# Attention inner loop: per-group delays of the probability-times-value matmuls, and the drain and store slots derived from them

A Trainium2 kernel in raw Bass, reviewed for correctness before it was run.

## The reference

~~~python
import numpy as np
import jax
import jax.numpy as jnp
def _softmax(x, axis=-1):
    return jax.nn.softmax(x, axis=axis)
def _gelu(x):
    return jax.nn.gelu(x, approximate=True)
def _silu(x):
    return jax.nn.silu(x)
def _sigmoid(x):
    return jax.nn.sigmoid(x)
def _layernorm(x, axis=-1, eps=1e-05):
    m = jnp.mean(x, axis=axis, keepdims=True)
    v = jnp.var(x, axis=axis, keepdims=True)
    return (x - m) / jnp.sqrt(v + eps)
def _scatter_add(tgt, idx, src, axis=0):
    return tgt.at[idx].add(src)
def _segment_sum(src, seg, n):
    return jax.ops.segment_sum(src, seg, n)
kernel_name = 'mk_adaln_ffn_d1_seqx_r2_6d4edf'
def setup_inputs(seed: int=0):
    np.random.seed(seed)
    _w = jnp.asarray
    def _rec_inputs():
        import jax
        import jax.numpy as jnp
        _rk = jax.random.key(seed)
        x = -0.0002928 + 1 * jax.random.normal(jax.random.fold_in(_rk, 1), (2, 2048, 512), jnp.float32)
        _lenS = 2048 - jax.random.randint(jax.random.fold_in(_rk, 7), (2,), 0, max(1, 2048 // 4) + 1, jnp.int32)
        _lenS2 = 2048 - jax.random.randint(jax.random.fold_in(_rk, 8), (2,), 0, max(1, 2048 // 4) + 1, jnp.int32)
        cond_64 = -0.0184271 + 1.00439 * jax.random.normal(jax.random.fold_in(_rk, 12), (2, 64), jnp.float32)
        _validS = jnp.arange(2048)[None, :] < _lenS[:, None]
        _validS2 = jnp.arange(2048)[None, :] < _lenS2[:, None]
        _causal = jnp.tril(jnp.ones((2048, 2048), dtype=bool))
        mask_BxS_bf1 = jnp.ones((2, 2048), dtype=bool)
        return (x, cond_64, mask_BxS_bf1)
    x, cond_64, mask_BxS_bf1 = _rec_inputs()
    def _L0_cond_setup():
        import jax, jax.numpy as jnp
        import numpy as np
        DIM = 512
        HEADS = 16
        DIM_HEAD = 64
        SCALE = 8.0
        def ln(x, g, eps=1e-05):
            mean = x.mean(axis=-1, keepdims=True)
            var = ((x - mean) ** 2).mean(axis=-1, keepdims=True)
            return (x - mean) * jax.lax.rsqrt(var + eps) * g
        def l2norm(t):
            n = jnp.maximum(jnp.linalg.norm(t, axis=-1, keepdims=True), 1e-12)
            return t / n
        def rel_pos_bias(n, w0, b0, g0, w1, b1, g1, w2, b2, dtype):
            pos = jnp.arange(-n + 1, n, dtype=dtype)[:, None]
            h = jax.nn.silu(ln(pos @ w0 + b0, g0))
            h = jax.nn.silu(ln(h @ w1 + b1, g1))
            h = h @ w2 + b2
            i = jnp.arange(n)
            idx = i[:, None] - i[None, :] + n - 1
            bias = h[idx]
            return jnp.transpose(bias, (2, 0, 1))
        key = jax.random.key(seed)
        ks = jax.random.split(key, 16)
        b, n = (2, 1024)
        inner = HEADS * DIM_HEAD
        s = 0.02
        return {'x': jax.random.normal(ks[0], (b, n, DIM), jnp.float32), 'mask': jnp.ones((b, n), dtype=bool), 'g_norm': jnp.ones((DIM,), jnp.float32), 'Wq': jax.random.normal(ks[1], (DIM, inner), jnp.float32) * s, 'Wkv': jax.random.normal(ks[2], (DIM, 2 * DIM_HEAD), jnp.float32) * s, 'q_scale': jnp.ones((DIM_HEAD,), jnp.float32), 'k_scale': jnp.ones((DIM_HEAD,), jnp.float32), 'null_kv': jax.random.normal(ks[3], (2, DIM_HEAD), jnp.float32), 'null_attn_bias': jax.random.normal(ks[4], (HEADS,), jnp.float32), 'w0': jax.random.normal(ks[5], (1, DIM), jnp.float32) * s, 'b0': jnp.zeros((DIM,), jnp.float32), 'g0': jnp.ones((DIM,), jnp.float32), 'w1': jax.random.normal(ks[6], (DIM, DIM), jnp.float32) * s, 'b1': jnp.zeros((DIM,), jnp.float32), 'g1': jnp.ones((DIM,), jnp.float32), 'w2': jax.random.normal(ks[7], (DIM, HEADS), jnp.float32) * s, 'b2': jnp.zeros((HEADS,), jnp.float32), 'Wout': jax.random.normal(ks[8], (inner, DIM), jnp.float32) * s, 'g_out': jnp.ones((DIM,), jnp.float32)}
    _L0_cond_all = _L0_cond_setup()
    _L0_cond_in = {k: v for k, v in _L0_cond_all.items() if k in ('g_norm', 'Wq', 'Wkv', 'q_scale', 'k_scale', 'null_attn_bias', 'w0', 'b0', 'g0', 'w1', 'b1', 'g1', 'w2', 'b2', 'Wout', 'g_out')}
    del _L0_cond_all
    def _L0_ffn_setup():
        import jax, jax.numpy as jnp
        import numpy as np
        IN_F = 512
        OUT_F = 512
        B, S = (8, 2048)
        def _pack_ternary(tern):
            enc = (tern + 1.0).astype(jnp.int32).reshape(-1)
            return (enc[0::4] | enc[1::4] << 2 | enc[2::4] << 4 | enc[3::4] << 6).astype(jnp.int32)
        key = jax.random.key(seed)
        kx, kw = jax.random.split(key)
        x = jax.random.normal(kx, (B, S, IN_F), dtype=jnp.float32)
        w = jax.random.normal(kw, (OUT_F, IN_F), dtype=jnp.float32) * 0.02
        scale = jnp.maximum(jnp.mean(jnp.abs(w)), 1e-05)
        wn = w / scale
        tern = jnp.sign(wn) * (jnp.abs(wn) > 0.5).astype(jnp.float32)
        packed = _pack_ternary(tern)
        bias = jnp.zeros((OUT_F,), dtype=jnp.float32)
        return {'x': x, 'packed_weight': packed, 'weight_scale': scale.reshape(1), 'bias': bias}
    _L0_ffn_all = _L0_ffn_setup()
    _L0_ffn_in = {k: v for k, v in _L0_ffn_all.items() if k in ('packed_weight', 'weight_scale', 'bias')}
    del _L0_ffn_all
    return {'x': x, 'cond_64': cond_64, 'mask_BxS_bf1': mask_BxS_bf1, 'L0_cond_g_norm': _L0_cond_in['g_norm'], 'L0_cond_Wq': _L0_cond_in['Wq'], 'L0_cond_Wkv': _L0_cond_in['Wkv'], 'L0_cond_q_scale': _L0_cond_in['q_scale'], 'L0_cond_k_scale': _L0_cond_in['k_scale'], 'L0_cond_null_attn_bias': _L0_cond_in['null_attn_bias'], 'L0_cond_w0': _L0_cond_in['w0'], 'L0_cond_b0': _L0_cond_in['b0'], 'L0_cond_g0': _L0_cond_in['g0'], 'L0_cond_w1': _L0_cond_in['w1'], 'L0_cond_b1': _L0_cond_in['b1'], 'L0_cond_g1': _L0_cond_in['g1'], 'L0_cond_w2': _L0_cond_in['w2'], 'L0_cond_b2': _L0_cond_in['b2'], 'L0_cond_Wout': _L0_cond_in['Wout'], 'L0_cond_g_out': _L0_cond_in['g_out'], 'L0_ffn_packed_weight': _L0_ffn_in['packed_weight'], 'L0_ffn_weight_scale': _L0_ffn_in['weight_scale'], 'L0_ffn_bias': _L0_ffn_in['bias']}
def reference(x, cond_64, mask_BxS_bf1, L0_cond_g_norm, L0_cond_Wq, L0_cond_Wkv, L0_cond_q_scale, L0_cond_k_scale, L0_cond_null_attn_bias, L0_cond_w0, L0_cond_b0, L0_cond_g0, L0_cond_w1, L0_cond_b1, L0_cond_g1, L0_cond_w2, L0_cond_b2, L0_cond_Wout, L0_cond_g_out, L0_ffn_packed_weight, L0_ffn_weight_scale, L0_ffn_bias):
    import jax
    import jax.numpy as jnp
    def _L0_cond_ref(x, mask, g_norm, Wq, Wkv, q_scale, k_scale, null_kv, null_attn_bias, w0, b0, g0, w1, b1, g1, w2, b2, Wout, g_out):
        import jax, jax.numpy as jnp
        import numpy as np
        DIM = 512
        HEADS = 16
        DIM_HEAD = 64
        SCALE = 8.0
        def ln(x, g, eps=1e-05):
            mean = x.mean(axis=-1, keepdims=True)
            var = ((x - mean) ** 2).mean(axis=-1, keepdims=True)
            return (x - mean) * jax.lax.rsqrt(var + eps) * g
        def l2norm(t):
            n = jnp.maximum(jnp.linalg.norm(t, axis=-1, keepdims=True), 1e-12)
            return t / n
        def rel_pos_bias(n, w0, b0, g0, w1, b1, g1, w2, b2, dtype):
            pos = jnp.arange(-n + 1, n, dtype=dtype)[:, None]
            h = jax.nn.silu(ln(pos @ w0 + b0, g0))
            h = jax.nn.silu(ln(h @ w1 + b1, g1))
            h = h @ w2 + b2
            i = jnp.arange(n)
            idx = i[:, None] - i[None, :] + n - 1
            bias = h[idx]
            return jnp.transpose(bias, (2, 0, 1))
        b, n, _ = x.shape
        xn = ln(x, g_norm)
        q = (xn @ Wq).reshape(b, n, HEADS, DIM_HEAD).transpose(0, 2, 1, 3)
        kv = xn @ Wkv
        k, v = (kv[..., :DIM_HEAD], kv[..., DIM_HEAD:])
        nk = jnp.broadcast_to(null_kv[0], (b, 1, DIM_HEAD))
        nv = jnp.broadcast_to(null_kv[1], (b, 1, DIM_HEAD))
        k = jnp.concatenate([nk, k], axis=1)
        v = jnp.concatenate([nv, v], axis=1)
        q = l2norm(q) * q_scale
        k = l2norm(k) * k_scale
        sim = jnp.einsum('bhid,bjd->bhij', q, k) * SCALE
        bias = rel_pos_bias(n, w0, b0, g0, w1, b1, g1, w2, b2, q.dtype)
        null_bias = jnp.broadcast_to(null_attn_bias[:, None, None], (HEADS, n, 1))
        attn_bias = jnp.concatenate([null_bias, bias], axis=-1)
        sim = sim + attn_bias
        neg = -jnp.finfo(sim.dtype).max
        causal = jnp.triu(jnp.ones((n, n + 1), dtype=bool), k=2)
        sim = jnp.where(causal, neg, sim)
        m = jnp.pad(mask, ((0, 0), (1, 0)), constant_values=True)[:, None, None, :]
        sim = jnp.where(m, sim, neg)
        attn = jax.nn.softmax(sim, axis=-1)
        out = jnp.einsum('bhij,bjd->bhid', attn, v)
        out = out.transpose(0, 2, 1, 3).reshape(b, n, HEADS * DIM_HEAD)
        return ln(out @ Wout, g_out)
    def _L0_ffn_ref(x, packed_weight, weight_scale, bias):
        import jax, jax.numpy as jnp
        import numpy as np
        IN_F = 512
        OUT_F = 512
        B, S = (8, 2048)
        def _pack_ternary(tern):
            enc = (tern + 1.0).astype(jnp.int32).reshape(-1)
            return (enc[0::4] | enc[1::4] << 2 | enc[2::4] << 4 | enc[3::4] << 6).astype(jnp.int32)
        n = OUT_F * IN_F
        shifts = jnp.array([0, 2, 4, 6], dtype=jnp.int32)
        enc = (packed_weight[None, :] >> shifts[:, None] & 3).reshape(-1)[:n]
        w = (enc.astype(jnp.float32) - 1.0).reshape(OUT_F, IN_F) * weight_scale
        act_scale = 127.0 / jnp.maximum(jnp.max(jnp.abs(x), axis=-1, keepdims=True), 1e-05)
        x_dq = jnp.clip(jnp.round(x * act_scale), -128.0, 127.0) / act_scale
        return jnp.einsum('bsi,oi->bso', x_dq, w) + bias
    x = x + _L0_ffn_ref(_L0_cond_ref(x, mask_BxS_bf1, L0_cond_g_norm, L0_cond_Wq, L0_cond_Wkv, L0_cond_q_scale, L0_cond_k_scale, cond_64, L0_cond_null_attn_bias, L0_cond_w0, L0_cond_b0, L0_cond_g0, L0_cond_w1, L0_cond_b1, L0_cond_g1, L0_cond_w2, L0_cond_b2, L0_cond_Wout, L0_cond_g_out), L0_ffn_packed_weight, L0_ffn_weight_scale, L0_ffn_bias)
    return x
_drawn_inputs = setup_inputs
def setup_inputs(seed=0):
    import zlib
    import numpy as np
    out = dict(_drawn_inputs(seed))
    spreads = {'L0_cond_g_norm': (1.0, 0.2),
     'L0_cond_q_scale': (1.0, 0.2),
     'L0_cond_k_scale': (1.0, 0.2),
     'L0_cond_b0': (0.0, 0.8),
     'L0_cond_g0': (1.0, 0.6),
     'L0_cond_b1': (0.0, 0.8),
     'L0_cond_g1': (1.0, 0.6),
     'L0_cond_b2': (0.0, 2.0),
     'L0_cond_g_out': (1.0, 0.2),
     'L0_ffn_bias': (0.0, 0.1)}
    factors = {'L0_cond_w0': 5.042, 'L0_cond_w1': 3.894, 'L0_cond_w2': 4.883}
    for name, (base, spread) in spreads.items():
        noise = np.random.default_rng([zlib.crc32(name.encode()), seed]).standard_normal(out[name].shape)
        drawn = base * np.exp(spread * noise) if base else spread * noise
        out[name] = jnp.asarray(drawn.astype(out[name].dtype))
    for name, factor in factors.items():
        out[name] = (out[name] * factor).astype(out[name].dtype)
    return out
~~~

## The kernel before

This version passed the check below.

Parts that the change does not touch are left out, as marked.

~~~python
from contextlib import ExitStack
import concourse.bass as bass
from concourse import mybir
from concourse.alu_op_type import AluOpType as ALU
F32 = mybir.dt.float32
F16 = mybir.dt.float16
BF16 = mybir.dt.bfloat16
I32 = mybir.dt.int32
U8 = mybir.dt.uint8
ACT = mybir.ActivationFunctionType
AX = mybir.AxisListType
P = 128
B = 2
S = 2048
D = 512
H = 16
DH = 64
KC = D // P
NT = S // P
NB = S // 512
QKW = H * DH + DH
V0 = QKW + H
PROJ = V0 + DH
REST = PROJ - H * DH
VW = DH + 1
VS = 2 * DH + 1
EPS = 1e-5
WSCALE = 64.0
UNIT = 64.0
SCORE = 8.0 / UNIT ** 2
HEADROOM = 15.0
MASKED = -30000.0
LEAD = 256
TABW = LEAD + S
TW = S
NEARER = (0, 1, 5, 9)
ROUND = 1.5 * 2.0 ** 23
HALVED = 0.5 / UNIT
LEAST = (1e-12 * WSCALE * HALVED) ** 2
HP = H // 2
BLOCKS = tuple(reversed(range(NB)))
UNITS = [(i, j) for i in BLOCKS for j in range(4 * i + 4)]
NU = len(UNITS)
RING = 10
LRING = 8
WORK = 16928
OUT_AT = 4096
LATE_AT = 12288
LAG = 6
JOIN = 15
Q_BANK = (0, 2)
REST_BANK = 4
PASSES = ((0, 0), (0, 1), (1, 0))
WHOLE_KEYS = (3,)
WHOLE = tuple(k for k, (i, j) in enumerate(UNITS) if j in WHOLE_KEYS and j < 4 * i)
POOL_LOW = tuple(k for k in range(NU) if k not in WHOLE)
SUMS = 3
SUM_TILES = (range(0, 3), range(3, 6), range(6, 8))
LATE = (0, 0, 1)
NULLS = {UNITS.index((i, 4 * i + 1)): i for i in BLOCKS}
DRAINS = {UNITS.index((i, 4 * i + 1 + q)) + LAG + LATE[q] + 1: (i, q) for i in BLOCKS for q in range(3)}
STORES = {UNITS.index((i, 4 * i + 3)) + LAG + LATE[2] + 2: i for i in BLOCKS}
def unit(k):
    i, j = UNITS[k]
    return i, j, P * max(0, j - 4 * i)
def turn(i):
    return NB - 1 - i
def sum_bank(i, q):
    return 4 + (SUMS * turn(i) + q) % 4
def since(eng, semaphore, count):
    if count > 0:
        eng.wait_ge(semaphore, count)
def steps(*phases):
    for s in range(max(at + NT + max(lag for _, lag in stages) for at, stages in phases)):
        for at, stages in phases:
            for stage, lag in stages:
                t = s - at - lag
                if 0 <= t < NT:
                    stage(t, t % 2)
def build(nc, x, cond, mask, g_norm, Wq, Wkv, q_scale, k_scale, null_bias, w0, b0, g0, w1, b1, g1,
          w2, b2, Wout, g_out, packed, w_scale, f_bias, out):
    table = nc.dram_tensor("bias_table", (H, TABW), F32, kind="Internal").ap()
    with ExitStack() as ctx:
        def sb(name, shape, dt):
            return ctx.enter_context(nc.sbuf_tensor(name, shape, dt))
        def sem(name):
            return ctx.enter_context(nc.semaphore(name))
        ps = ctx.enter_context(nc.psum_tensor("ps", [P, 8, 512], F32))
        ident = sb("ident", [P, P], F32)
        ident16 = sb("ident16", [P, P], F16)
        identb = sb("identb", [P, P], BF16)
        flip = sb("flip", [P, P], F32)
        flip16 = sb("flip16", [P, P], F16)
        pos = sb("pos", [P, NT], F32)
        ones_h = sb("ones_h", [H, P], F32)
        minus_half = sb("minus_half", [P, H + 1], F32)
        wq = sb("wq", [P, 2, KC, H * DH], F16)
        w_rest = sb("w_rest", [P, 2, KC, REST], F16)
        wout = sb("wout", [P, 2, 2 * KC, D], F16)
        gn = sb("gn", [P, KC], F32)
        gn_w = sb("gn_w", [P, KC], F32)
        ternT = sb("ternT", [P, KC, D], BF16)
        gout_b = sb("gout_b", [P, D], F32)
        fbias_b = sb("fbias_b", [P, D], F32)
        dequant = sb("dequant", [P, 1], F32)
        qs_b = sb("qs_b", [P, DH], F32)
        qk_scale = sb("qk_scale", [P, DH], F32)
        null_v = sb("null_v", [P, VW], F32)
        null_shift = sb("null_shift", [P, H], F32)
        mask8 = sb("mask8", [P, B * NT], U8)
        maskf = sb("maskf", [P, B * NT], F32)
        mask_r = sb("mask_r", [P, B * NT], F32)
        qo = sb("qo", [P, H, S // 2], F32)
        qT = qo[:, :, :].bitcast(F16)
        o_all = qo[:, :, :].rearrange("p h (t d) -> p h t d", d=DH)
        kT = sb("kT", [P, 2, S], F16)
        vals = sb("vals", [P, NT, VS], F16)
        vals_w = sb("vals_w", [P, len(WHOLE_KEYS), VW], F32)
        p_null = sb("p_null", [P, NT, H], F32)
        tab = sb("tab", [P, 2, TW], F32)
        work = sb("work", [P, WORK], F32)
        cursor = [0]
        def carve(region, *shape):
            n = 1
            for s in shape:
                n *= s
            a = region[:, cursor[0]:cursor[0] + n]
            cursor[0] += n
            if len(shape) == 2:
                return a.rearrange("p (a b) -> p a b", a=shape[0])
            if len(shape) == 3:
                return a.rearrange("p (a b c) -> p a b c", a=shape[0], b=shape[1])
            return a
        flat_tab = tab[:, :, :].rearrange("p e c -> p (e c)")
        cursor[0] = 0
        x_re = carve(flat_tab, 2, D)
        x_in = carve(flat_tab, 2, D)
        xn = x_in
        xhl = carve(flat_tab, 2, D).bitcast(F16).rearrange("p u (a n) -> p u a n", a=2)
        xT = carve(flat_tab, 2, KC * P).bitcast(F16).rearrange("p u (a c r) -> p u a c r", a=2, r=P)
        cursor[0] = 0
        rest = carve(work, 2, REST)
        sq = carve(work, QKW)
        kn = carve(work, 2, DH)
        khl = carve(work, 2, 2 * DH).bitcast(F16).rearrange("p a (f w) -> p a f w", w=DH)
        assert cursor[0] <= OUT_AT
        cursor[0] = LATE_AT
        qn = carve(work, 2, H * DH)
        qhl = carve(work, 2, H * DH).bitcast(F16).rearrange("p a (h w) -> p a h w", w=P)
        assert cursor[0] <= WORK
        def q_part(u, low):
            first = qhl[:, u, 0, 0:1]
            return bass.AP(first.tensor, first.offset + (DH if low else 0),
                           [first.ap[0], [2 * P, HP], [DH if low else 3 * DH, 2], [1, DH]])
        cursor[0] = 0
        probs = carve(work, RING, 1024).rearrange("p r (e c) -> p r e c", e=2)
        low = carve(work, LRING, 512).bitcast(F16).rearrange("p r (e c) -> p r e c", e=2)
        high = probs.bitcast(BF16).rearrange("p r e (c two) -> p r e c two", two=2)[:, :, :, :, 1]
        assert NU % RING == 0 and NU % LRING == 0
        null_tmp = carve(work, 2, 8 * VW).rearrange("p u (t d) -> p u t d", t=8)
        o_part = carve(work, 8, VW)
        o_sum = carve(work, 2, 8 * DH).rearrange("p u (t d) -> p u t d", t=8)
        assert cursor[0] <= WORK
        stats = sb("stats", [P, 2, 6], F32)
        mv = sb("mv", [P, 2, 2], F32)
        ve = sb("ve", [P, 2, 1], F32)
        rstd = sb("rstd", [P, 2, 1], F32)
        ss = sb("ss", [P, 2, H + 1], F32)
        root = sb("root", [P, 2, H + 1], F32)
        least = sb("least", [P, H + 1], F32)
        near = sb("near", [P, H + 1], F32)
        quot = sb("quot", [P, H + 1], F32)
        twice = sb("twice", [P, H + 1], F32)
        rinv = sb("rinv", [P, 2, H + 1], F32)
        rec = sb("rec", [P, 2, 8], F32)
        cursor[0] = OUT_AT
        o_hl = carve(work, 2, H * DH).bitcast(F16).rearrange("p u (a n) -> p u a n", a=2)
        oT = carve(work, 2, H * DH).bitcast(F16).rearrange("p u (a c r) -> p u a c r", a=2, r=P)
        y = carve(work, 2, D)
        xb = carve(work, 2, D)
        yq = carve(work, 2, D // 2).bitcast(BF16)
        yT = carve(work, 2, D // 2).bitcast(BF16).rearrange("p u (c r) -> p u c r", c=KC)
        o_fin = carve(work, 2, D)
        assert cursor[0] <= LATE_AT
        amax = sb("amax", [P, 1], F32)
        amx = sb("amx", [P, 2, 1], F32)
        arec = sb("arec", [P, 1], F32)
        ascale = sb("ascale", [P, 1], F32)
        rowscale = sb("rowscale", [P, NT], F32)
        flat = qo[:, :, :].rearrange("p h s -> p (h s)")
        cursor[0] = 0
        w1_sb = carve(flat, KC, D)
        w2_sb = carve(flat, KC, H)
        w0_b, b0_b, g0_b, b1_b, g1_b = (carve(flat, D) for _ in range(5))
        hid_e = carve(flat, 2, 2, D + 1)
        hid = hid_e[:, :, :, 0:D]
        hid_q = carve(flat, 2, D // 2 + 1).bitcast(BF16)
        hid_g = carve(flat, 2, 2, D)
        hid_s = carve(flat, 2, 2, D)
        hidT = carve(flat, 2, 2, D).rearrange("p l u (c r) -> p l u c r", c=KC)
        nk_b, nk_w, nk_n = (carve(flat, DH) for _ in range(3))
        assert cursor[0] <= H * S // 2
        cursor[0] = 0
        wq_in = carve(work, KC * H * DH)
        wout_in = [carve(work, KC * D) for _ in range(2)]
        null_prod = carve(work, H * DH)
        wkv_in = carve(work, KC, 2 * DH)
        w_null = carve(work, NT * H // KC)
        cursor[0] = LATE_AT - TABW
        bias_t = carve(work, TABW)[0:H, :]
        packed_sb = carve(work, D).bitcast(I32)
        tern_i = carve(work, KC, D).bitcast(I32)
        tern = carve(work, KC, D // 2).bitcast(BF16)
        w_gained = carve(work, KC, REST)
        assert cursor[0] <= WORK
        v_mean = sb("v_mean", [P, 3], F32)
        w_mean = sb("w_mean", [P, KC], F32)
        m_var = sb("m_var", [P, 2, 2, 1], F32)
        m_rstd = sb("m_rstd", [P, 2, 2, 1], F32)
        b2_c = sb("b2_c", [H, 1], F32)
        nb_c = sb("nb_c", [H, 1], F32)
        nb_b = sb("nb_b", [P, H], F32)
        ws_b = sb("ws_b", [P, 1], F32)
        qk_abs = sb("qk_abs", [P, 1], F32)
        bmaxs = sb("bmaxs", [H, NT], F32)
        bmax = sb("bmax", [H, 1], F32)
        bmax2 = sb("bmax2", [H, 1], F32)
        shift = sb("shift", [H, 1], F32)
        diag = sb("diag", [H, H], F32)
        nk_ss = sb("nk_ss", [P, 1], F32)
        nk_sm = sb("nk_sm", [P, 1], F32)
        nk_r = sb("nk_r", [P, 1], F32)
        ld_in, ld_w1, ld_mid, ld_w2, ld_small, ld_gain, ld_tern, ld_proj, ld_out, ld_mask = (sem(n) for n in (
            "ld_in", "ld_w1", "ld_mid", "ld_w2", "ld_small", "ld_gain", "ld_tern", "ld_proj", "ld_out", "ld_mask"))
        consts = sem("consts")
        tern_chain, tern_ready, tern_turned, tern_copied = (sem(n) for n in (
            "tern_chain", "tern_ready", "tern_turned", "tern_copied"))
        setup_chain, null_done, null_rs, wn_prod, wn_sum, rest_chain, rest_done = (sem(n) for n in (
            "setup_chain", "null_done", "null_rs", "wn_prod", "wn_sum", "rest_chain", "rest_done"))
        w_gain, wq_high, wq_low, wo_high, wo_low = (sem(n) for n in (
            "w_gain", "wq_high", "wq_low", "wo_high", "wo_low"))
        M = [{n: sem(f"m{l}_{n}") for n in ("h", "q", "rstd", "g", "s", "T", "Tc", "mm")}
             for l in range(2)]
        centre, w_sums, w_centred = (sem(n) for n in ("centre", "w_sums", "w_centred"))
        bias_row, bias_most, bias_chain, bias_done, shift_mm, null_shift_ok, table_stored = (sem(n) for n in (
            "bias_row", "bias_most", "bias_chain", "bias_done", "shift_mm", "null_shift_ok", "table_stored"))
        b_proj, b_qc = [sem(f"b_proj{part}") for part in range(3)], sem("b_qc")
        b_xd, b_qd = ([sem(f"{n}{u}") for u in range(2)] for n in ("b_xd", "b_qd"))
        x_ld, c_xr, c_out = ([sem(f"{n}{u}") for u in range(2)] for n in ("x_ld", "c_xr", "c_out"))
        b_st, b_mv, b_ve, b_rstd, b_xn, b_xTh, b_xTl, b_sq, b_sr, b_ss, b_root, b_near, b_rinv, b_vT = (
            sem(n) for n in ("b_st", "b_mv", "b_ve", "b_rstd", "b_xn", "b_xTh", "b_xTl",
                             "b_sq", "b_sr", "b_ss", "b_root", "b_near", "b_rinv", "b_vT"))
        mask_ready, mask_mm, ones_set, b_sall = (sem(n) for n in ("mask_ready", "mask_mm", "ones_set", "b_sall"))
        b_qn, b_kn, b_hi, b_khi, b_lo, b_klo, b_turned, b_cd, b_snd, b_pn = (sem(n) for n in (
# ... lines 255 to 265 left out
        CB = 2 * NU
# ... lines 267 to 269 left out
        SPLIT_Q = {5 + 3 * c: c for c in range(KC)}
        SPLIT_O = {6 + 3 * c: c for c in range(KC)}
        block = ctx.enter_context(nc.Block())
        @block.sync
        def _(sp):
# ... lines 275 to 301 left out
            def batch(b):
                def load_x(t, u):
                    since(sp, b_xTl, NT * b + t - 1)
                    alone(sp)
                    sp.dma_start(x_in[:, u, :], x[b, t * P:(t + 1) * P, :]).then_inc(x_ld[u], 16)
                    if b == 0 and t == 7:
                        sp.wait_ge(bias_done, 1)
                        alone(sp)
# ... lines 310 to 317 left out
                def turn_q(t, u):
                    g = NT * b + t
                    if t == 0 and b:
                        sp.wait_ge(c_low, NT * b)
                    elif t == 0:
                        sp.wait_ge(M[1]["mm"], NT)
                    sp.wait_ge(b_lo, g + 1)
                    sp.dma_start_transpose(qT[:, :, t * P:(t + 1) * P],
                                           qhl[:, u, :, :].rearrange("p h w -> p (h w)")).then_inc(b_qd[u], 16)
                def attend():
# ... lines 328 to 330 left out
                    with sp.Fori(0, HP) as hp:
                        for i in BLOCKS:
                            k = UNITS.index((i, 4 * i + 3))
                            sp.wait_ge(biased, (b * HP + hp - 1) * NU + k + 1 + CB)
                            sp.wait_ge(tab_ld, 16 * ((b * HP + hp) * NB + turn(i)) + 16)
                            alone(sp)
                            src = bass.AP(table.tensor, hp * (2 * TABW) + 1 + P + 512 * i, [[1, P], [TABW, 2], [1, 512]])
                            sp.dma_start(tab[:, :, 512 * i:512 * i + 512], src).then_inc(tab_ld, 16)
                    sp.wait_ge(expd, (b + 1) * HP * NU)
                    alone(sp)
                def reload_x(t, u):
# ... lines 342 to 344 left out
                def turn_o(t, u):
                    g = NT * b + t
                    if t == 0:
                        sp.wait_ge(pv_done, (b + 1) * HP * NU + RING)
                    sp.wait_ge(c_low, g + 1)
                    sp.wait_ge(c_z, g + 1)
# ... lines 351 to 366 left out
        def _(pool):
# ... lines 368 to 440 left out
            def batch(b):
# ... lines 442 to 457 left out
                def low_part(hp, k):
                    n = (b * HP + hp) * NU + k
                    i, j, c0 = unit(k)
                    r = k % RING
# ... lines 462 to 483 left out
                def c_resid(t, u):
                    if t == 0:
                        pool.wait_ge(pv_done, (b + 1) * HP * NU + RING)
                    pool.wait_ge(c_xr[u], 8 * (NT * b + t - u) + 16)
                    pool.wait_ge(c_fin, NT * b + t + 1)
# ... lines 489 to 498 left out
        def _(act):
# ... lines 500 to 550 left out
            def batch(b):
# ... lines 552 to 609 left out
                def exps(hp, k):
                    n = (b * HP + hp) * NU + k
                    i, j, c0 = unit(k)
                    act.wait_ge(biased, n + 1 + CB)
# ... lines 614 to 630 left out
                def heads(hp, first):
                    for k in range(NU):
                        exps(hp, k)
                        if k in NULLS:
                            null_part(hp, NULLS[k])
                        if k in STORES:
                            store_o(hp, STORES[k])
                        if not first and k + NU in STORES:
                            store_o(hp - 1, STORES[k + NU])
                def attend():
                    act.wait_ge(b_sall, b + 1)
# ... lines 642 to 646 left out
                    act.wait_ge(o_stored, (b + 1) * HP * NB + 2 - 1)
                    act.wait_ge(pv_done, (b + 1) * HP * NU + RING - (RING - 4))
                def store_last(t, u):
                    if t:
# ... lines 651 to 671 left out
        def _(dve):
# ... lines 673 to 803 left out
            def batch(b):
# ... lines 805 to 873 left out
                def bias(hp, k):
                    n = (b * HP + hp) * NU + k
                    i, j, c0 = unit(k)
                    if i == BLOCKS[0] and j in NEARER:
                        dve.wait_ge(tab_ld, 16 * ((b * HP + hp) * NB + NEARER.index(j) + 1) + 16)
                    dve.wait_ge(scored, n + 1)
# ... lines 880 to 885 left out
                def drain(hp, i, q):
                    m = (b * HP + hp) * NB + turn(i)
                    if q == 2:
                        dve.wait_ge(pv_done, (b * HP + hp) * NU + UNITS.index((i, 4 * i + 3)) + 1 + RING)
                    else:
                        dve.wait_ge(summed, 2 * m + q + 1)
# ... lines 892 to 905 left out
                def heads(hp, first):
                    for k in range(NU):
                        if k in DRAINS:
                            drain(hp, *DRAINS[k])
                        if not first and k + NU in DRAINS:
                            drain(hp - 1, *DRAINS[k + NU])
                        bias(hp, k)
                def attend():
# ... lines 914 to 923 left out
                    for k in sorted(DRAINS):
                        if k >= NU:
                            drain(HP - 1, *DRAINS[k])
                def c_stat(t, u):
# ... lines 928 to 932 left out
                    dve.bn_aggr(mv[:, u, :], stats[:, u, :]).then_inc(c_mv, 1)
                    dve.wait_ge(c_mv, g + 1)
                    dve.tensor_scalar(ve[:, u, :], mv[:, u, 1:2], EPS * WSCALE ** 2, None, ALU.add
                                      ).then_inc(c_ve, 1)
                def c_norm(t, u):
                    g = NT * b + t
                    dve.wait_ge(c_mv, g + 1)
                    since(dve, c_yq, g)
                    dve.scalar_tensor_tensor(out=y[:, u, :], in0=ps[:, 2 + u, :], scalar=mv[:, u, 0:1], in1=gout_b[:, :],
                                             op0=ALU.subtract, op1=ALU.mult).then_inc(c_zn, 1)
                def c_quant(t, u):
                    g = NT * b + t
                    dve.wait_ge(c_zn, g + 1 + 2)
                    dve.tensor_reduce(amax[:, :], y[:, u, :], AX.X, ALU.max, apply_absolute_value=True
                                      ).then_inc(c_am, 1)
                    dve.wait_ge(c_am, g + 1)
                    dve.wait_ge(c_rstd, g + 1)
                    dve.tensor_scalar(amx[:, u, :], amax[:, :], rstd[:, u, :], 1e-5, ALU.mult, ALU.max).then_inc(c_amx, 1)
                    dve.wait_ge(c_amx, g + 1)
                    dve.reciprocal(arec[:, :], amx[:, u, :]).then_inc(c_rec, 1)
                    dve.tensor_scalar(rowscale[:, t:t + 1], amx[:, u, :], dequant[:, 0:1], None, ALU.mult
                                      ).then_inc(c_rs, 1)
                    dve.wait_ge(c_rec, g + 1)
                    dve.tensor_scalar(ascale[:, :], arec[:, :], 127.0, rstd[:, u, :], ALU.mult, ALU.mult).then_inc(c_as, 1)
                    dve.wait_ge(c_as, g + 1 + 2)
                    dve.tensor_scalar(y[:, u, :], y[:, u, :], ascale[:, 0:1], 127.0, ALU.mult, ALU.min
                                      ).then_inc(c_y1, 1)
                    dve.wait_ge(c_y1, g + 1 + 2)
                    dve.tensor_scalar(y[:, u, :], y[:, u, :], -128.0, ROUND, ALU.max, ALU.add).then_inc(c_y2, 1)
                    dve.wait_ge(c_y2, g + 1)
                    since(dve, c_yTd[u], 16 * (g // 2))
                    dve.tensor_scalar(yq[:, u, :], y[:, u, :], ROUND, None, ALU.subtract).then_inc(c_yq, 1)
                def c_final(t, u):
                    g = NT * b + t
                    dve.wait_ge(c_f, g + 1 + 2)
                    dve.wait_ge(c_xb, g + 1 + 2)
                    dve.wait_ge(c_rs, g + 1)
                    dve.wait_ge(c_out[u], 8 * (g - u) + 16)
                    dve.scalar_tensor_tensor(out=o_fin[:, u, :], in0=ps[:, 5 + u, :],
                                             scalar=rowscale[:, t:t + 1], in1=xb[:, u, :],
                                             op0=ALU.mult, op1=ALU.add).then_inc(c_fin, 1)
                return project, attend, [(c_stat, 3), (c_norm, 3), (c_final, 6), (c_quant, 3)]
            project0, attend0, output0 = batch(0)
            project1, attend1, output1 = batch(1)
            steps((0, network), (JOIN, project0))
            attend0()
            steps((0, output0), (JOIN, project1))
            attend1()
            steps((0, output1))
        @block.tensor
        def _(pe):
            for s, n in ((b_vT, 2), (b_turned, 2), (pv_done, RING), (c_z, 2), (c_f, 2)):
                pe.sem_inc(s, n)
            pe.wait_ge(consts, 14)
            def m_turn(layer):
                def f(t, u):
                    s = M[layer]
                    pe.wait_ge(s["s"], t + 1)
                    since(pe, s["Tc"], t)
                    for c in range(KC):
                        last = pe.transpose(ps[:, layer, c * P:(c + 1) * P],
                                            hid_s[:, layer, u, c * P:(c + 1) * P], ident[:, :])
                    last.then_inc(s["T"], 1)
                return f
            def m_first(t, u):
                if t == 0:
                    pe.wait_ge(w_centred, KC)
                pe.wait_ge(M[0]["Tc"], t + 1)
                since(pe, M[1]["h"], t - 1)
                for c in range(KC):
                    last = pe.matmul(ps[:, 2 + u, :], hidT[:, 0, u, c, :], w1_sb[:, c, :], start=c == 0,
                                     stop=c == KC - 1)
                last.then_inc(M[0]["mm"], 1)
            def m_ternary(t, u):
                if t == 2:
                    pe.wait_ge(tern_ready, 1)
                    for c in range(KC):
                        for s in range(KC):
                            at = (c % 2) * D + s * P
                            last = pe.transpose(ps[:, 4 + c // 2, :].bitcast(BF16)[:, at:at + P],
                                                tern[:, s, c * P:(c + 1) * P], identb[:, :])
                    last.then_inc(tern_turned, 1)
            def m_second(t, u):
                if t == 0:
                    pe.wait_ge(tern_copied, 2)
                    pe.wait_ge(ld_w2, 16)
                pe.wait_ge(M[1]["Tc"], t + 1)
                since(pe, bias_row, t - 1)
                for c in range(KC):
                    last = pe.matmul(ps[0:H, 4 + u, 0:P], w2_sb[:, c, :], hidT[:, 1, u, c, :], start=c == 0,
                                     stop=c == KC - 1)
                last.then_inc(M[1]["mm"], 1)
            def mask_turned(t, u):
                if t == 6:
                    pe.wait_ge(mask_ready, 1)
                    pe.matmul(ps[:, 6, 64:64 + B * NT], flip[:, :], maskf[:, :], start=True, stop=True).then_inc(mask_mm, 1)
            def shift_spread(t, u):
                if t == NT - 1:
                    pe.wait_ge(bias_chain, 5)
                    pe.matmul(ps[:, 6, 0:H], ones_h[:, :], diag[:, :], start=True, stop=True).then_inc(shift_mm, 1)
            network = [(m_first, 2), (m_turn(1), 3), (m_turn(0), 1), (m_ternary, 0), (m_second, 3), (mask_turned, 0),
                       (shift_spread, 6)]
            def batch(b):
                def b_project(*columns):
                    def f(t, u):
                        g = NT * b + t
                        if g == 0:
                            pe.wait_ge(wq_low, KC)
                            pe.wait_ge(wo_low, 2 * KC)
                            pe.wait_ge(rest_done, 1)
                        pe.wait_ge(b_xd[u], 16 * (g // 2 + 1))
                        for n in columns:
                            w = (512, 512, REST)[n]
                            if n == 2:
                                since(pe, b_qc, g)
                            else:
                                pe.wait_ge(b_qn, g + 1)
                            if g == 0:
                                pe.wait_ge(*((M[0]["Tc"], NT), (M[1]["Tc"], NT), (bias_row, NT - 1))[n])
                            elif g == 1 and n < 2:
                                pe.wait_ge(M[1]["h"], NT)
                            elif t == 1 and n < 2:
                                pe.wait_ge(c_zn, NT * b + 2)
                            bank = REST_BANK if n == 2 else Q_BANK[u] + n
                            for k, (rows, cols) in enumerate(PASSES):
                                for c in range(KC):
                                    right = wq[:, cols, c, 512 * n:512 * n + w] if n < 2 else w_rest[:, cols, c, :]
                                    last = pe.matmul(ps[:, bank, 0:w], xT[:, u, rows, c, :], right,
                                                     start=k == c == 0, stop=k == len(PASSES) - 1 and c == KC - 1)
                            last.then_inc(b_proj[n], 1)
                    return f
                def b_turn_k(t, u):
                    g = NT * b + t
                    pe.wait_ge(b_klo, g + 1)
                    pe.wait_ge(b_cd, g + 1)
                    pe.wait_ge(b_vl, g + 1 + min(t + 2, NT) - t)
                    for a in range(2):
                        last = pe.matmul(ps[:, 7, a * P:(a + 1) * P],
                                         khl[:, u, 2 * a:2 * a + 2, :].rearrange("p a d -> p (a d)"),
                                         flip16[:, :], start=True, stop=True)
                    last.then_inc(b_turned, 1)
                def b_turn_v(t, u):
                    g = NT * b + t
                    pe.wait_ge(b_qc, g + 1)
                    pe.wait_ge(b_vl, g + 1)
                    since(pe, b_cd, g)
                    pe.matmul(ps[:, 7, 2 * P:2 * P + DH], flip[:, :], rest[:, u, DH + H:REST], start=True, stop=True).then_inc(b_vT, 1)
                project = [(b_project(2), 3), (b_project(1), 3), (b_turn_v, 4), (b_project(0), 3), (b_turn_k, 5)]
                def score(hp, k):
                    n = (b * HP + hp) * NU + k
                    i, j, c0 = unit(k)
                    pe.wait_ge(biased, n - 1 + CB)
                    for e in range(2):
                        pe.matmul(ps[:, 2 * (k % 2) + e, c0:512], kT[:, 0, j * P:(j + 1) * P],
                                  qT[:, 2 * hp + e, 512 * i + c0:512 * i + 512], start=True, stop=False)
                    for e in range(2):
                        last = pe.matmul(ps[:, 2 * (k % 2) + e, c0:512], kT[:, 1, j * P:(j + 1) * P],
                                         qT[:, 2 * hp + e, 512 * i + c0:512 * i + 512], start=False, stop=True)
                    last.then_inc(scored, 1)
                def weigh(hp, k, q):
                    n = (b * HP + hp) * NU + k
                    i, j, c0 = unit(k)
                    m = (b * HP + hp) * NB + turn(i)
                    tiles = [t for t in SUM_TILES[q] if t // 2 >= j - 4 * i]
                    if not tiles:
                        return
                    rings = (k % RING, k % LRING)
                    if j == 0:
                        pe.wait_ge(o_added, 3 * m + q + 3)
                    pe.wait_ge(expd, n + 1)
                    if k in WHOLE:
                        for t in tiles:
                            last = pe.matmul(
                                ps[:, sum_bank(i, q), (t % SUMS) * VS:(t % SUMS) * VS + VW],
                                probs[:, rings[0], t % 2, (t // 2) * P:(t // 2 + 1) * P],
                                vals_w[:, WHOLE_KEYS.index(j), :], start=False, stop=False, skip_group_check=True)
                        if q == 2:
                            last.then_inc(pv_done, 1)
                        return
                    for part, parts in enumerate((high, low)):
                        if part:
                            pe.wait_ge(low_pool, (b * HP + hp) * len(POOL_LOW) + POOL_LOW.index(k) + 1)
                        for t in tiles:
                            s, e = t // 2, t % 2
                            w = (VS, VW)[part]
                            last = pe.matmul(
                                ps[:, sum_bank(i, q), (t % SUMS) * VS:(t % SUMS) * VS + w],
                                parts[:, rings[part], e, s * P:(s + 1) * P], vals[:, j, 0:w],
                                start=(part == 0 and j == 0 and t % SUMS == 0),
                                stop=(part == 1 and j == 4 * i + s), skip_group_check=True)
                    if q == 2:
                        last.then_inc(pv_done, 1)
                    elif j == 4 * i + 1 + q:
                        last.then_inc(summed, 1)
                def weigh_slot(hp, s):
                    for late, qs in ((1, (2,)), (0, (0, 1))):
                        k = s - LAG - late
                        for q in qs:
                            if 0 <= k < NU:
                                weigh(hp, k, q)
                            elif k < 0 and hp:
                                weigh(hp - 1, k + NU, q)
                def attend():
                    pe.wait_ge(b_cd, NT * (b + 1) + 1)
                    pe.wait_ge(b_vl, NT * (b + 1) + 1)
                    pe.wait_ge(ones_set, b + 1)
                    pe.wait_ge(b_vw, 2 * len(WHOLE_KEYS) * (b + 1))
                    pe.wait_ge(b_pn, b + 1)
                    for u in range(2):
                        pe.wait_ge(b_qd[u], 16 * (NT // 2) * (b + 1))
                    for hp in range(HP):
                        for k in range(NU):
                            score(hp, k)
                            weigh_slot(hp, k)
                    for k in range(NU, NU + LAG + 1):
                        weigh_slot(HP - 1, k)
                def c_project(t, u):
                    g = NT * b + t
                    pe.wait_ge(c_Td[u], 16 * (g // 2 + 1))
                    pe.wait_ge(c_zn, g + 1)
                    for k, (rows, cols) in enumerate(PASSES):
                        for c in range(2 * KC):
                            last = pe.matmul(ps[:, 2 + u, :], oT[:, u, rows, c, :], wout[:, cols, c, :],
                                             start=k == c == 0, stop=k == len(PASSES) - 1 and c == 2 * KC - 1)
                    last.then_inc(c_z, 1)
                def c_ternary(t, u):
                    g = NT * b + t
                    pe.wait_ge(c_yTd[u], 16 * (g // 2 + 1))
                    pe.wait_ge(c_fin, g + 1)
                    for c in range(KC):
                        last = pe.matmul(ps[:, 5 + u, :], yT[:, u, c, :], ternT[:, c, :], start=c == 0,
                                         stop=c == KC - 1)
                    last.then_inc(c_f, 1)
                return project, attend, [(c_ternary, 5), (c_project, 2)]
            project0, attend0, output0 = batch(0)
            project1, attend1, output1 = batch(1)
            steps((0, network), (JOIN, project0))
            attend0()
            steps((0, output0), (JOIN, project1))
            attend1()
            steps((0, output1))
_INS = ["x", "cond_64", "mask_BxS_bf1", "L0_cond_g_norm", "L0_cond_Wq", "L0_cond_Wkv", "L0_cond_q_scale",
        "L0_cond_k_scale", "L0_cond_null_attn_bias", "L0_cond_w0", "L0_cond_b0", "L0_cond_g0",
        "L0_cond_w1", "L0_cond_b1", "L0_cond_g1", "L0_cond_w2", "L0_cond_b2", "L0_cond_Wout",
        "L0_cond_g_out", "L0_ffn_packed_weight", "L0_ffn_weight_scale", "L0_ffn_bias"]
def kernel(**inputs):
    import numpy as np
    import concourse.bacc as bacc
    from concourse.bass_utils import run_bass_kernel_spmd
    nc = bacc.Bacc("TRN2", target_bir_lowering=False, num_devices=1)
    arrays, args = {}, []
    for name in _INS:
        a = np.ascontiguousarray(inputs[name])
        if a.dtype == np.bool_:
            a = a.view(np.uint8)
        arrays[f"in_{name}"] = a
        args.append(nc.dram_tensor(f"in_{name}", a.shape, mybir.dt.from_np(a.dtype), kind="ExternalInput").ap())
    args.append(nc.dram_tensor("out_x", (B, S, D), F32, kind="ExternalOutput").ap())
    build(nc, *args)
    r = run_bass_kernel_spmd(nc, [arrays], core_ids=[0])
    return r.results[0]["out_x"]
~~~

## The change

The probability-times-value sums of each query block are split into three PSUM groups. The change gives each group its own delay behind the scores, `LATE = (0, 2, 3)`, so that the matmuls of the later groups and the drains that follow them spread over more slots. `weigh_slot` now derives the unit of each group from `LATE`, latest group first. The drain table, the store table and the closing loop follow the same constant.

~~~diff
--- before.py
+++ after.py
@@ -55,9 +55,9 @@
 WHOLE = tuple(k for k, (i, j) in enumerate(UNITS) if j in WHOLE_KEYS and j < 4 * i)
 POOL_LOW = tuple(k for k in range(NU) if k not in WHOLE)
 SUMS = 3
 SUM_TILES = (range(0, 3), range(3, 6), range(6, 8))
-LATE = (0, 0, 1)
+LATE = (0, 2, 3)
 NULLS = {UNITS.index((i, 4 * i + 1)): i for i in BLOCKS}
 DRAINS = {UNITS.index((i, 4 * i + 1 + q)) + LAG + LATE[q] + 1: (i, q) for i in BLOCKS for q in range(3)}
 STORES = {UNITS.index((i, 4 * i + 3)) + LAG + LATE[2] + 2: i for i in BLOCKS}
 def unit(k):
@@ -1124,15 +1124,14 @@
                         last.then_inc(pv_done, 1)
                     elif j == 4 * i + 1 + q:
                         last.then_inc(summed, 1)
                 def weigh_slot(hp, s):
-                    for late, qs in ((1, (2,)), (0, (0, 1))):
-                        k = s - LAG - late
-                        for q in qs:
-                            if 0 <= k < NU:
-                                weigh(hp, k, q)
-                            elif k < 0 and hp:
-                                weigh(hp - 1, k + NU, q)
+                    for q in reversed(range(3)):
+                        k = s - LAG - LATE[q]
+                        if 0 <= k < NU:
+                            weigh(hp, k, q)
+                        elif k < 0 and hp:
+                            weigh(hp - 1, k + NU, q)
                 def attend():
                     pe.wait_ge(b_cd, NT * (b + 1) + 1)
                     pe.wait_ge(b_vl, NT * (b + 1) + 1)
                     pe.wait_ge(ones_set, b + 1)
@@ -1143,9 +1142,9 @@
                     for hp in range(HP):
                         for k in range(NU):
                             score(hp, k)
                             weigh_slot(hp, k)
-                    for k in range(NU, NU + LAG + 1):
+                    for k in range(NU, NU + LAG + LATE[2]):
                         weigh_slot(HP - 1, k)
                 def c_project(t, u):
                     g = NT * b + t
                     pe.wait_ge(c_Td[u], 16 * (g // 2 + 1))
~~~

## The check

The check is the build for the chip, then a run in the instruction-level simulator with its race detector on. The run must end, and the outputs must be finite and agree with the reference within bounds. The ways it can end:

A. it passes
B. a data race: two accesses to the same memory (SBUF, PSUM or DRAM) that nothing orders, a PSUM bank conflict among them
C. a semaphore race: a wait that different increments can meet, or an increment or clear that is not ordered with a wait and can change what the wait sees
D. deadlock or hang: instructions wait on each other for ever, whether the build finds the cycle, the simulator stops, or the run times out
E. NaN or inf turns up in an output or on the way
F. wrong values: finite, but they differ from the reference by more than the check allows
G. a read of memory that was never written or still holds another tile's data, or an access out of bounds
H. the build refuses the kernel: no space, an operand or instruction that the hardware rules do not allow, or a check of the builder such as low-precision accumulation
I. the chip stops the program with an error

## The review, before the run

**Slots.** Blocks 3, 2, 1, 0 start at units 0, 16, 28, 36, and `NU` is 40. Group q of unit k now runs in PE slot k+6, k+8 or k+9.

**Safe: closing loop.** `range(NU, NU + LAG + LATE[2])` gives slots 40 to 48. The last q=2 work is 39+9 = 48, so nothing is dropped.

**Safe: `pv_done`.** It is incremented in q=2, still the last reader of a ring entry, and the q=2 tiles are never empty. A ring entry is freed in slot k+9 and needed again for unit k+10. PE slot k+9 depends only on bias k+7, so `RING` = 10 closes without a cycle. The low ring also frees early enough: unit k+8 is first weighed in slot k+14.

**Safe: `summed`.** The PE increments it in slots 12, 15, 24+6=30-range and onward in block order. Around the tight place it is block 1 q0 in slot 39, q1 in 42, then block 0 q0 in 43, q1 in 46. The order still matches `2 * m + q + 1`.

**Safe: dictionary keys.** The `DRAINS` keys are 20, 23, 25 / 32, 35, 37 / 40, 43, 45 / 44, 47, 49. None collide. `STORES` becomes 26, 38, 46, 50.

**Not safe: drain order.** The old keys were 20, 21, 23, 32, 33, 35, 40, 41, 43, 44, 45, 47, which rise in the order of 3·m+q. The new ones do not. Block 0 q0 (m=3, index 9) drains at 44. Block 1 q2 (m=2, index 8) drains at 45. Block 0 has only four units, so its first group overtakes the delayed last group of block 1.

Every counter built on 3·m+q assumes that drain order. The PE wait `pe.wait_ge(o_added, 3 * m + q + 3)` shows the scheme. With four banks, index n needs drain n−4, that is n−3 drains, which implies an initial value of 6.

**Consequence on the Vector engine.** The body of `drain` is partly hidden. It takes PSUM plus the null part into `o_part`, then a sum with `o_part` into `o_sum`, and for q=2 the reciprocal into `rec`. That is a read-after-write chain on one engine.

The Trainium skill's page "VectorE: DVE Perf Modes" says the pipeline drain does not make such a chain safe and a semaphore is needed. The visible code obeys this everywhere, for example `dve.wait_ge(c_am, g + 1)` straight after the increment. The drain chain should therefore wait on its own semaphores at a count from 3·m+q+1.

For index 9 that count is 10 drains. At slot 44 only indices 0 to 7 and 9 have been added, which makes 9. The tenth is index 8, which stands later in the same instruction stream. The Vector engine would wait for itself.

This first happens in the second head pair, k=4, through `drain(hp - 1, *DRAINS[k + NU])`. `bias` for that slot never runs, so PE slot 46 stops in `pe.wait_ge(biased, n - 1 + CB)`. ACT then stops as well.

**If the chain does not wait that way.** Then index 12 (next head pair, q0, bank 4, slot 46) waits for nine drains. Index 9 can satisfy that count while index 8 is still being read from bank 4 in Vector slot 45. The score wait of PE slot 46 only proves bias 44. The `start=True` matmul would race the drain and collide in the bank. That would be a data race, but it lies after the hang.

**Other bank reuses.** Index 5 starts in slot 25 after drain 23. Index 8 starts in 37 after 35. Index 11 starts in 45 after 43. The counts hold for all of these.

**Stores.** Block 1 is stored in ACT slot 46, after an exp that waits on bias 46, so it follows drain 45. Shapes, dtypes and numerics are unchanged.

The place that deserves least trust is the `DRAINS` order at 44 and 45 against counts in 3·m+q.

Chances: A 6%, B 14%, C 2%, D 74%, E 1%, F 2%, G 1%, H 0%, I 0%.

Forecast: D

## The result

The version deadlocked.

~~~text
DeadlockException: Deadlock detected!
simulate(): machine quiescent with 30 timeline(s) still parked — deadlock:
  core 0 I-11093: parked on DeviceAcquire { device: Engine { engine: PE, component: WAIT_STAGE }, role: OTHER, parts: DeviceParts { mask: 65535, mode: 0 } }
  core 0 I-11093: parked on SemWait { wait: SyncWait { sync_type: semaphore, id: 197, ant_name: Some("biased"), wait_mode: sem_ge_imm, wait_value: Some(125), wait_reg: None }, receive_overhead_ns: 29 }
  core 0 I-11094: parked on DeviceAcquire { device: Engine { engine: PE, component: WAIT_STAGE }, role: OTHER, parts: DeviceParts { mask: 65535, mode: 0 } }
  core 0 I-11095: parked on DeviceAcquire { device: Engine { engine: PE, component: WAIT_STAGE }, role: OTHER, parts: DeviceParts { mask: 65535, mode: 0 } }
  core 0 I-11096: parked on DeviceAcquire { device: Engine { engine: PE, component: WAIT_STAGE }, role: OTHER, parts: DeviceParts { mask: 65535, mode: 0 } }
  core 0 I-11098: parked on DeviceAcquire { device: Engine { engine: PE, component: WAIT_STAGE }, role: OTHER, parts: DeviceParts { mask: 65535, mode: 0 } }
  core 0 I-11099: parked on DeviceAcquire { device: Engine { engine: PE, component: WAIT_STAGE }, role: OTHER, parts: DeviceParts { mask: 65535, mode: 0 } }
  core 0 I-11101: parked on DeviceAcquire { device: Engine { engine: PE, component: WAIT_STAGE }, role: OTHER, parts: DeviceParts { mask: 65535, mode: 0 } }
  core 0 I-11102: parked on DeviceAcquire { device: Engine { engine: PE, component: WAIT_STAGE }, role: OTHER, parts: DeviceParts { mask: 65535, mode: 0 } }
  core 0 I-1278: parked on SemWait { wait: SyncWait { sync_type: semaphore, id: 198, ant_name: Some("expd"), wait_mode: sem_ge_reg, wait_value: None, wait_reg: Some("Pool_tmp_1272") }, receive_overhead_ns: 8 }
  core 0 I-27037: parked on SemWait { wait: SyncWait { sync_type: semaphore, id: 197, ant_name: Some("biased"), wait_mode: sem_ge_reg, wait_value: None, wait_reg: Some("SP_tmp_246") }, receive_overhead_ns: 0 }
  core 0 I-27206: parked on SemWait { wait: SyncWait { sync_type: semaphore, id: 204, ant_name: Some("o_rec"), wait_mode: sem_ge_reg, wait_value: None, wait_reg: Some("DVE_tmp_6279") }, receive_overhead_ns: 11 }
  core 0 I-3
~~~

## The repair

A later version passed the same check. Against the failing version:

~~~diff
--- before.py
+++ after.py
@@ -1,9 +1,10 @@
+import itertools
 from contextlib import ExitStack
 import concourse.bass as bass
 from concourse import mybir
 from concourse.alu_op_type import AluOpType as ALU
 F32 = mybir.dt.float32
 F16 = mybir.dt.float16
 BF16 = mybir.dt.bfloat16
 I32 = mybir.dt.int32
 U8 = mybir.dt.uint8
@@ -52,19 +53,21 @@
 REST_BANK = 4
 PASSES = ((0, 0), (0, 1), (1, 0))
 WHOLE_KEYS = (3,)
 WHOLE = tuple(k for k, (i, j) in enumerate(UNITS) if j in WHOLE_KEYS and j < 4 * i)
 POOL_LOW = tuple(k for k in range(NU) if k not in WHOLE)
 SUMS = 3
 SUM_TILES = (range(0, 3), range(3, 6), range(6, 8))
 LATE = (0, 2, 3)
 NULLS = {UNITS.index((i, 4 * i + 1)): i for i in BLOCKS}
-DRAINS = {UNITS.index((i, 4 * i + 1 + q)) + LAG + LATE[q] + 1: (i, q) for i in BLOCKS for q in range(3)}
+DRAINS = {}
+for i, q in itertools.product(BLOCKS, range(3)):
+    DRAINS[max([UNITS.index((i, 4 * i + 1 + q)) + LAG + LATE[q] + 1] + [slot + 1 for slot in DRAINS])] = (i, q)
 STORES = {UNITS.index((i, 4 * i + 3)) + LAG + LATE[2] + 2: i for i in BLOCKS}
 def unit(k):
     i, j = UNITS[k]
     return i, j, P * max(0, j - 4 * i)
 def turn(i):
     return NB - 1 - i
 def sum_bank(i, q):
     return 4 + (SUMS * turn(i) + q) % 4
 def since(eng, semaphore, count):
~~~

## Which parts matter

Each of these was run through the same check:

- only the part of the repair at lines 1 to 1 (from `from contextlib import ExitStack`) of the failing version: deadlocked, as before

## Why

The cause is `LATE = (0, 2, 3)` feeding `DRAINS = {UNITS.index((i, 4 * i + 1 + q)) + LAG + LATE[q] + 1: (i, q) ...}`. The Vector engine drains in the order of the dictionary's keys. The counts number the sums by block and group, n = 3·m + q, as in the visible wait `pe.wait_ge(o_added, 3 * m + q + 3)`. The two orders must agree.

Blocks 3, 2, 1, 0 begin at units 0, 16, 28, 36. With the old `LATE = (0, 0, 1)`, block 1 q2 drained at 35+6+1+1 = 43 and block 0 q0 at 37+6+0+1 = 44. With the new values the keys for indices 0 to 11 are 20, 23, 25, 32, 35, 37, 40, 43, 45, 44, 47, 49. Index 9 (block 0, q0) now comes before index 8 (block 1, q2). Block 0 follows so closely that its undelayed first group overtakes the delayed last group of block 1.

The message fits this place. PE waits for `biased` at 125. In `score` the value is `n - 1 + CB` with `CB = 2 * NU` = 80, so n = 46, which is `score(1, 6)` of the first batch. ACT's wait `n + 1 + CB` shows that the increment reaching 125 belongs to bias n = 44, `bias(1, 4)`. PE already passed 124 at n = 45, so `bias(1, 3)` is done.

In the Vector engine's `heads`, only `drain(hp - 1, *DRAINS[k + NU])` with k + NU = 44 stands between `bias(1, 3)` and `bias(1, 4)`. That is the drain of index 9, and the Vector engine is parked on `o_rec`. So PE waits for `bias(1, 4)`, which stands in the Vector stream behind a drain that never finishes.

Inside that drain, the wait on `o_rec` accounts for the hang. Eight drains precede it. The increment it lacks belongs to index 8 at key 45, later in the same stream, so the engine waits for itself. SP's wait on `biased` and Pool's wait on `expd` fit as followers of the same stop.

The body of `drain` is left out, and the `o_rec` value sits in a register (`DVE_tmp_6279`). That the missing increment belongs to index 8, and the Vector engine being what increments `o_rec`, are therefore inferred from the numbering scheme, the stopping place and the repair.

The repair builds `DRAINS` in the order of the indices and gives each drain `max` of its own slot and one past every slot already taken. The result is 20, 23, 25, 32, 35, 37, 40, 43, 45, 46, 47, 49. Only block 0 q0 moves, from 44 to 46. Drain n is then again the (n+1)-th, and every count in 3·m + q means what it says.

This is a cure, since no wait was weakened or removed. It also means that nine drains once more imply that index 8 is among them. That is what index 12 needs before it reuses bank 4, if `o_added` starts at 6 as its wait suggests.

`import itertools` is needed only because the loop uses `itertools.product`. The import alone deadlocked as before. `LATE`, `weigh_slot`, the closing loop and `STORES` stay as in the failing version and are not at fault on their own. Going back to the old `LATE` would also restore the order, and the kernel with that value and the old `weigh_slot` passed.

## On a chip

It would most likely hang on a chip too: the Vector engine's later instructions, among them the drain expected to raise `o_rec`, stand behind the wait in the same stream. This rests on the code and on the Trainium skill's page "Debugging Trainium Hangs", which lists unsatisfiable semaphore waits among the causes of kernel hangs; no chip run is shown.

## The review in hindsight

The forecast was right, and for the cause that the run bears out. The deciding step was to write out all twelve drain slots and set them beside 3·m+q: "Block 0 q0 (m=3, index 9) drains at 44. Block 1 q2 (m=2, index 8) drains at 45." From the read-after-write rule and the style of the visible waits it then argued that the hidden chain counts its own steps. It placed the stop at PE slot 46 in `pe.wait_ge(biased, n - 1 + CB)`, which is the 125 in the message, and put the Vector engine in the drain at k=4 of the second head pair.

One passage is flawed without bearing on the result. For `summed` it says "in slots 12, 15, 24+6=30-range", while the code gives 13+6 = 19 and 14+8 = 22 for block 3, and 31 and 34 for block 2. The order it needed, 39, 42, 43, 46 at the tight place, was counted correctly.

## What to carry to other kernels

When a change gives pipeline parts different delays, list the resulting slots and compare their order with the number that the semaphore counts are built on. Look first where the shortest block follows another, since its undelayed part can overtake the delayed part before it. A count-based wait inside one engine's stream cannot be met by an increment that stands later in that stream. If the order has to hold, build the schedule in that order, as the repair does, rather than letting a formula per item decide.
